# A change to a kernel

A Trainium2 kernel in raw Bass. Each change is traced through the code before it is run; then its result is given, and at the end why.

## The inputs

From the reference program:

~~~python
kernel_name = 'mk_conv_preact_d4_conv_nchw512_r2_edd2a7'
~~~

The reference program's inputs, by name, type and shape:

~~~text
x: float32 [8, 256, 32, 32]
L0_conv_in_w: float32 [256, 256]
L0_conv_in_b: float32 [256]
L0_conv_c1_w: float32 [128, 128]
L0_conv_c1_b: float32 [128]
L0_conv_c2_w: float32 [128, 128, 2, 2]
L0_conv_c2_b: float32 [128]
L0_conv_c3_w: float32 [128, 128, 2, 2]
L0_conv_c3_b: float32 [128]
L0_conv_out_w: float32 [256, 128]
L0_conv_out_b: float32 [256]
L0_conv_xw1: float32 [40, 128]
L0_conv_dtw1: float32 [128, 8]
L0_conv_dtb1: float32 [128]
L0_conv_Al1: float32 [128, 16]
L0_conv_Dv1: float32 [128]
L0_conv_g1: float32 [128]
L0_conv_be1: float32 [128]
L0_conv_xw2: float32 [40, 128]
L0_conv_dtw2: float32 [128, 8]
L0_conv_dtb2: float32 [128]
L0_conv_Al2: float32 [128, 16]
L0_conv_Dv2: float32 [128]
L0_conv_g2: float32 [128]
L0_conv_be2: float32 [128]
L0_conv_xw3: float32 [40, 128]
L0_conv_dtw3: float32 [128, 8]
L0_conv_dtb3: float32 [128]
L0_conv_Al3: float32 [128, 16]
L0_conv_Dv3: float32 [128]
L0_conv_g3: float32 [128]
L0_conv_be3: float32 [128]
L1_conv_qkv_w: float32 [768, 256]
L1_conv_qkv_b: float32 [768]
L1_conv_proj_w: float32 [256, 256]
L1_conv_proj_b: float32 [256]
L2_conv_wdw: float32 [4, 64, 1, 3, 3]
L2_conv_bdw: float32 [4, 64]
L2_conv_gdw: float32 [4, 64]
L2_conv_bedw: float32 [4, 64]
L2_conv_mdw: float32 [4, 64]
L2_conv_vdw: float32 [4, 64]
L2_conv_ws: float32 [4, 4, 1, 1]
L2_conv_bs: float32 [4]
L2_conv_gs: float32 [4]
L2_conv_bes: float32 [4]
L2_conv_ms: float32 [4]
L2_conv_vs: float32 [4]
L2_conv_wo: float32 [256, 256, 1, 1]
L2_conv_bo: float32 [256]
L2_conv_go: float32 [256]
L2_conv_beo: float32 [256]
L2_conv_mo: float32 [256]
L2_conv_vo: float32 [256]
L3_conv_w_qkv: float32 [256, 768]
L3_conv_b_qkv: float32 [768]
L3_conv_w_out: float32 [256, 256]
L3_conv_b_out: float32 [256]
L3_conv_gamma1: float32 [256]
L3_conv_beta1: float32 [256]
L3_conv_gamma2: float32 [256]
L3_conv_beta2: float32 [256]
~~~

## The kernel

This version passes the check below. Parts that the changes do not touch are left out, as marked.

~~~python
from contextlib import ExitStack
import concourse.bass as bass
from concourse import mybir
F32 = mybir.dt.float32
F32R = mybir.dt.float32r
ACT = mybir.ActivationFunctionType
ALU = mybir.AluOpType
AX = mybir.AxisListType
P = 128
B, C, HH, WW = 8, 256, 32, 32
L = HH * WW
CT = C // P
N = 512
NC = L // N
HEADS, DH = 8, 32
GH = 4
GROUPS = HEADS // GH
KT = L // P
D_IN, NST, R_DT = 128, 16, 8
DPG = P // NST
SG = D_IN // DPG
L2, L3 = L // 4, L // 16
W3 = L2 + L3
COLS = 2 * L + W3
PASS_AT = (0, L, 2 * L)
PASS_W = (L, L, W3)
# ... lines 27 to 32 left out
PHASES = GROUPS * NC
# ... lines 34 to 37 left out
PHASE_ROWS = sum(HALF_ROWS) // NC
POOL_SUMS = (0, 1, 2, 3, 5, 6)
DVE_SUMS = (0, 1, 2, 3, 4, 5, 6)
SMALL_U = 1.0 / 128
# ... lines 42 to 44 left out
WOFF, WTOT = {}, 0
# ... lines 46 to 58 left out
        self.sem, self.per = sem, per
    def __call__(self, b, k):
        return self.sem, b * self.per + k
def build(nc, x, wpack, vpack, w8, out):
    with ExitStack() as ctx:
        sb = lambda name, shape, dt=F32: ctx.enter_context(nc.sbuf_tensor(name, shape, dt))
        def sig(name, per):
            return Signal(ctx.enter_context(nc.semaphore(name)), per)
        sem = lambda name: ctx.enter_context(nc.semaphore(name))
        xin = sb("xin", [P, CT, L])
        xr = sb("xr", [P, CT, L])
        xg = sb("xg", [P, CT, L])
        W = sb("W", [P, WTOT])
        V = sb("V", [P, VTOT])
        W8 = sb("W8", [R_DT, 3, 2, P])
        Wd = sb("Wd", [P, 3, P])
# ... lines 75 to 90 left out
        mhalf = sb("mhalf", [P, 1])
# ... lines 92 to 101 left out
        PS = ctx.enter_context(nc.psum_tensor("PS", [P, 8, N], F32))
        with ExitStack() as over:
            so = lambda name, shape, dt=F32: over.enter_context(nc.sbuf_tensor(name, shape, dt))
            Brep = so("Brep", [P, COLS])
            Crep = so("Crep", [P, COLS])
            work = so("work", [P, 12, L])
            yv = so("yv", [P, 3, L])
            f1 = so("f1", [P, L])
            f23 = so("f23", [P, W3])
            dstk = so("dstk", [P, 2, COLS], F32R)
            ustk = so("ustk", [P, 2, COLS], F32R)
        with ExitStack() as over:
            so = lambda name, shape, dt=F32: over.enter_context(nc.sbuf_tensor(name, shape, dt))
# ... lines 115 to 121 left out
            mx = so("mx", [P, NC, PHASE_ROWS])
            mboth = so("mboth", [P, PHASE_ROWS])
            nm = so("nm", [PHASE_ROWS, 2, P], F32R)
        with ExitStack() as over:
            so = lambda name, shape, dt=F32: over.enter_context(nc.sbuf_tensor(name, shape, dt))
            br = so("br", [P, 2, L])
# ... lines 128 to 135 stand in the diff
        sq = PT[:, 0, :, :]
        rstd = PT[:, 1, :, :]
        w_in = W[:, WOFF["in_w"]:WOFF["in_w"] + 512].rearrange("p (k m) -> p k m", k=2)
        w_c1 = W[:, WOFF["c1"]:WOFF["c1"] + 128]
        w_c2 = W[:, WOFF["c2"]:WOFF["c2"] + 512].rearrange("p (k m) -> p k m", k=4)
        w_c3 = W[:, WOFF["c3"]:WOFF["c3"] + 512].rearrange("p (k m) -> p k m", k=4)
        w_xb = W[:, WOFF["xb"]:WOFF["xb"] + 384].rearrange("p (s m) -> p s m", s=3)
        w_xc = W[:, WOFF["xc"]:WOFF["xc"] + 384].rearrange("p (s m) -> p s m", s=3)
# ... lines 144 to 151 left out
        prepared = sem("prepared")
# ... lines 153 to 158 left out
        gn_xa, gn_xb = sig("gn_xa", 4), sig("gn_xb", 4)
        xp_ps, xp_sb = sig("xp_ps", 2), sig("xp_sb", 2)
        f1_ps, f1_sb = sig("f1_ps", 2), sig("f1_sb", 2)
        f2_ps, f2_sb = sig("f2_ps", 1), sig("f2_sb", 1)
        f3_ps, f3_sb = sig("f3_ps", 1), sig("f3_sb", 1)
        pre_ps, brep_ps, crep_ps = sig("pre_ps", 3), sig("brep_ps", 3), sig("crep_ps", 3)
# ... lines 165 to 173 stand in the diff
        dA_sb, dBx_sb = sig("dA_sb", 64), sig("dBx_sb", 48)
        scanned, hC_sb, y_ps = sig("scanned", 96), sig("hC_sb", 48), sig("y_ps", 12)
        y_sb = sig("y_sb", 6)
        lm_ps, lm_d, lm_sq, lv_ps = sig("lm_ps", 4), sig("lm_d", 4), sig("lm_sq", 4), sig("lv_ps", 4)
        lv_ln, lv_rs, ln_n = sig("lv_ln", 4), sig("lv_rs", 4), sig("ln_n", 4)
        levels = sig("levels", 10)
        z_ps, z_sb, gated = sig("z_ps", 2), sig("z_sb", 1), sig("gated", 1)
# ... lines 181 to 202 left out
        NPREP = 38
        def norm_job(k):
            return [(L, yv[:, 0, :], xg[:, 1, :], 0, 0), (L, yv[:, 1, :], xg[:, 1, :], 0, 0),
                    (W3, yv[:, 2, 0:W3], work[:, 2, 0:W3], 6, 4),
                    (W3, yv[:, 2, N:N + W3], work[:, 3, 0:W3], 7, 5)][k]
# ... lines 208 to 212 left out
        def _(sp):
# ... lines 214 to 219 left out
            def attention(b, a):
                for g in range(GROUPS):
                    n = 4 * a + 2 * g
                    def queries(j):
                        for blk, part in enumerate((0, 1, 0)):
# ... lines 225 to 230 left out
                    for j in range(GH):
                        for blk, part in enumerate((0, 0, 1)):
# ... lines 233 to 257 left out
        def _(pool):
# ... lines 259 to 268 left out
            step_(pool.affine_select(out=gv, in_=gv, compare_op=ALU.is_ge, fill=0.0, base=0,
                                     pattern=[[-8, 16], [0, 8]], channel_multiplier=1))
            step_(pool.affine_select(out=gv, in_=gv, compare_op=ALU.is_ge, fill=0.0, base=7,
                                     pattern=[[8, 16], [0, 8]], channel_multiplier=-1))
            step_(pool.memset(e8[:, :], 1.0))
            step_(pool.affine_select(out=e8[:, :], in_=e8[:, :], compare_op=ALU.is_ge, fill=0.0, base=0,
                                     pattern=[[-NST, DPG]], channel_multiplier=1))
            step_(pool.affine_select(out=e8[:, :], in_=e8[:, :], compare_op=ALU.is_ge, fill=0.0, base=NST - 1,
# ... lines 277 to 282 left out
                s4 = sel32[:, :, :].rearrange("p g (d n) -> p g d n", n=NST)
                step_(pool.affine_select(out=s4, in_=s4, compare_op=ALU.not_equal, fill=1.0, base=base,
                                         pattern=[[-8, 8], [-1, 8], [0, NST]], channel_multiplier=1))
            step_(pool.memset(mean128[:, :], 1.0 / 128))
            step_(pool.memset(mean256[:, :], 1.0 / 256))
            step_(pool.memset(ones32[:, :], 1.0))
# ... lines 289 to 318 stand in the diff
                        pool.wait_ge(*y_ps(b, (n - 6) // 4 + 1))
                    if n == 0:
# ... lines 321 to 326 stand in the diff
                    else:
                        pool.wait_ge(*scanned(b, 32 + 4 * (n - 32) + 4))
                        two = lambda t: t.rearrange("p (d w) -> p d w", d=2)[:, :, 0:W3]
                        pool.tensor_tensor(two(slot), two(h), Crep[:, None, at:at + W3].broadcast_to((P, 2, W3)),
                                           ALU.mult).then_inc(hC_sb.sem, 1)
                pool.wait_ge(*x_new(b, 4))
                one = ones32[96:98, 0:1].broadcast_to((2, HEADS * L))
                pool.tensor_tensor(KS[96:98, :, :].rearrange("p h n -> p (h n)"), one, one,
                                   ALU.mult).then_inc(ones_in.sem, 1)
                for a in range(2):
# ... lines 337 to 339 left out
                    for ph in range(PHASES - 1):
                        if ph == 2:
                            pool.wait_ge(*pv_ps(b, (PHASES * a + 1) * KT))
                        for k in range(1, len(POOL_SUMS)):
# ... lines 344 to 348 left out
                            pool.tensor_tensor(total, first, PT[:, i % 3, :, :], ALU.add).then_inc(sum_pool.sem, 1)
# ... lines 350 to 353 left out
        def _(act):
# ... lines 355 to 358 left out
            act.activation(Aneg[:, :], v("Al", 0, 3 * SG), ACT.Exp).then_inc(logged, 1)
            act.activation(tmp6, v("bn_v", 0, 6), ACT.Ln, bias=eps[:, :]).then_inc(logged, 1)
            act.wait_ge(logged, 2)
            act.activation(tmp6, tmp6, ACT.Exp, scale=-0.5).then_inc(logged, 1)
            def group_norm(b, s, X):
                act.wait_ge(*gn_gv(b, s + 1))
                act.activation(lnv, PS[:, 6, 0:2], ACT.Ln, scale=4.0 / L, bias=eps[:, :]).then_inc(gn_ln.sem, 1)
                act.wait_ge(*gn_ln(b, s + 1))
                act.activation(rs, lnv, ACT.Exp, scale=-0.5).then_inc(gn_rs.sem, 1)
                act.wait_ge(*gn_rs(b, s + 1))
                act.wait_ge(*gn_sh(b, s + 1))
                act.activation(xg[:, 1, :], X[:, 1, :], ACT.Identity, scale=rs[:, 1:2],
                               bias=sh[:, 1:2]).then_inc(gn_xb.sem, 1)
            def block0(b):
                for c in range(NC):
# ... lines 374 to 430 stand in the diff
                    act.activation(t, ybuf, ACT.Square).then_inc(lm_sq.sem, 1)
                def norm_roots(k):
                    w, ybuf, t, mb, vb = norm_job(k)
                    act.wait_ge(*lv_ps(b, k + 1))
                    src = PS[:, vb:vb + 2, :].rearrange("p a n -> p (a n)")[:, 0:w] if w > N else PS[:, vb, 0:w]
                    act.activation(t, src, ACT.Ln, bias=eps[:, :]).then_inc(lv_ln.sem, 1)
                    act.wait_ge(*lv_ln(b, k + 1))
                    act.activation(t, t, ACT.Exp, scale=-0.5).then_inc(lv_rs.sem, 1)
                act.wait_ge(*rests_in(b, 8))
                act.wait_ge(*rests_pool(b, 4))
                for n in range(3 * SG):
# ... lines 442 to 444 left out
                    dst = src = decay_of(n)
                    if ps < 2:
                        act.activation(dst, src, ACT.Exp, scale=Aneg[:, ps * SG + g:ps * SG + g + 1]).then_inc(dA_sb.sem, 1)
                    else:
                        act.activation(dst[:, 0:L2], src[:, 0:L2], ACT.Exp,
                                       scale=Aneg[:, SG + g:SG + g + 1]).then_inc(dA_sb.sem, 1)
                        act.activation(dst[:, L2:W3], src[:, L2:W3], ACT.Exp,
                                       scale=Aneg[:, 2 * SG + g:2 * SG + g + 1]).then_inc(dA_sb.sem, 1)
# ... lines 453 to 461 left out
            def chan_norm(b, s, X, gamma, beta):
# ... lines 463 to 467 left out
                for c in range(NC):
                    n = NC * s + c
                    act.wait_ge(*cv_ps(b, n + 1))
                    act.activation(rstd[:, c, :], PS[:, 2 + c, :], ACT.Ln, bias=eps[:, :]).then_inc(cv_ln.sem, 1)
                    act.wait_ge(*cv_ln(b, n + 1))
                    act.activation(rstd[:, c, :], rstd[:, c, :], ACT.Exp, scale=-0.5).then_inc(cv_rs.sem, 1)
                for c in range(NC):
                    n = NC * s + c
                    act.wait_ge(*cn_n(b, 2 * n + 2))
                    act.activation(X[:, 1, c * N:c * N + N], X[:, 1, c * N:c * N + N], ACT.Identity,
                                   scale=v(gamma, 1), bias=v(beta, 1)).then_inc(cn_xb.sem, 1)
            def attention(b, a):
                bq = ("qkv_b1", "qkv_b3")[a]
                for g in range(GROUPS):
                    for kind in range(2):
                        n = 2 * g + kind
                        act.wait_ge(*qk_ps(b, 4 * a + n + 1))
                        if g == 1:
                            for done in (stackedq, stackedk)[kind][0]:
                                act.wait_ge(*done(b, (a + 1) * 48))
                        src = PS[:, 2 * kind:2 * kind + 2, :].rearrange("p a n -> p (a n)")
                        act.activation(piece[:, kind, 0, :], src, ACT.Identity,
                                       bias=v(bq, 2 * kind + g)).then_inc(qk_head.sem, 1)
                for q in range(2):
                    act.wait_ge(*v_ps(b, 2 * a + q + 1))
                    act.activation(Vt[:, 4 * q:4 * q + 4, :].rearrange("p k c -> p (k c)"),
                                   PS[:, 2 * q:2 * q + 2, :].rearrange("p a n -> p (a n)"), ACT.Copy).then_inc(v_sb.sem, 1)
                def neg_max(ph):
# ... lines 496 to 499 left out
                    act.activation(nm[:, 0, :], PS[0:PHASE_ROWS, 6, 0:P], ACT.Copy, scale=-1.0).then_inc(nm_head.sem, 1)
                def reciprocals(j):
                    act.wait_ge(*pv_ps(b, (j + 1) * KT))
                    act.activation(lr[:, 0, :], PS[:, 1, :], ACT.Ln).then_inc(den_ln.sem, 1)
# ... lines 504 to 506 left out
                    act.activation(lr[:, 1, :], lr[:, 0, :], ACT.Exp, scale=-1.0).then_inc(den_rc.sem, 1)
                neg_max(0)
                for ph in range(PHASES):
                    for kt in range(KT):
# ... lines 511 to 513 left out
                        if i % (PHASES * KT) >= 3:
                            act.wait_ge(*pv_ps(b, i - 2))
                            done = summed(a, *divmod(i % (PHASES * KT) - 3, KT))
                            if done:
                                act.wait_ge(*(sum_pool, sum_dve)[done[0]](b, done[1]))
                        for pr in range(2):
                            act.wait_ge(*s_ps(b, 2 * i + pr + 1))
                            act.activation(PT[:, i % 3, 2 * pr:2 * pr + 2, :], PS[:, 2 + 2 * pr:4 + 2 * pr, :],
                                           ACT.Exp, scale=SCALE).then_inc(p_sb.sem, 1)
# ... lines 523 to 525 left out
            def block2(b):
                for t in range(2):
                    for c in range(NC):
                        n = 2 * t + c
                        act.wait_ge(*dw_ps(b, n + 1))
                        act.activation(br[:, t, c * N:c * N + N], PS[:, n, :], ACT.Relu, scale=binv[:, t:t + 1],
                                       bias=bbias[:, t:t + 1]).then_inc(dw_sb.sem, 1)
                for m in range(2):
                    for c in range(NC):
                        n = 2 * m + c
                        act.wait_ge(*mix_ps(b, n + 1))
                        act.activation(zm[:, m, c * N:c * N + N], PS[:, 4 + n, :], ACT.Relu, scale=binv[:, 2 + m:3 + m],
                                       bias=bbias[:, 2 + m:3 + m]).then_inc(mix_sb.sem, 1)
                for m in range(2):
                    for c in range(NC):
                        n = 2 * m + c
                        act.wait_ge(*o_ps(b, 8 + n + 1))
                        act.activation(rl[:, n, :], PS[:, n, :], ACT.Relu, scale=binv[:, 4 + m:5 + m],
                                       bias=bbias[:, 4 + m:5 + m]).then_inc(wo_sb.sem, 1)
# ... lines 545 to 561 left out
        def _(dve):
# ... lines 563 to 567 left out
            def prep(ins):
                nprep[0] += 1
                ins.then_inc(prepared, 1)
                dve.wait_ge(prepared, nprep[0])
            prep(dve.tensor_copy(sel[:, :, :], sel32[:, :, :]))
            prep(dve.tensor_scalar(Aneg[:, :], Aneg[:, :], -1.0, None, ALU.mult))
            prep(dve.tensor_tensor(binv[:, :], tmp6, v("bn_g", 0, 6), ALU.mult))
            prep(dve.tensor_tensor(bbias[:, :], v("bn_b", 0, 6), v("bn_m", 0, 6), ALU.subtract))
            prep(dve.tensor_tensor(bbias[:, :], bbias[:, :], binv[:, :], ALU.mult))
            prep(dve.tensor_tensor(bbias[:, :], bbias[:, :], v("bn_be", 0, 6), ALU.add))
            prep(dve.tensor_tensor(bes[:, 0:1], v("be", 0), v("be", 1), ALU.add))
            prep(dve.tensor_tensor(bes[:, 1:3], v("be", 1, 2), v("be", 1, 2), ALU.add))
            prep(dve.tensor_tensor(id2[:, :], ident[:, 0:64], ident[:, 64:128], ALU.add))
            for t in range(2):
                for tap in range(9):
                    prep(dve.tensor_scalar(DW[:, t, tap, :], ident[:, :], v("wdw", 9 * t + tap), None, ALU.mult))
                for o in range(4):
                    prep(dve.tensor_scalar(MX[:, t, 64 * o:64 * o + 64], id2[:, :], v("ws", 4 * t + o), None, ALU.mult))
            for s in range(3):
                dve.wait_ge(folded, s + 1)
                prep(dve.tensor_copy(Wd[:, s, :], PS[:, s, 0:P]))
# ... lines 589 to 595 left out
            def norm_sum(b, s):
                dve.wait_ge(*gn_st(b, 4 * s + 4))
                dve.tensor_reduce(msum, quarter[:, :, :, 1], AX.X, ALU.add).then_inc(gn_sum.sem, 1)
            def norm_squares(b, s):
                dve.wait_ge(*gn_gm(b, s + 1))
                dve.tensor_tensor(dev, quarter[:, :, :, 1], PS[:, 7, 0:2, None].broadcast_to((P, CT, 4)),
                                  ALU.subtract).then_inc(gn_dev.sem, 1)
                dve.wait_ge(*gn_dev(b, s + 1))
                dve.tensor_tensor(dd, dev, dev, ALU.mult).then_inc(gn_dd.sem, 1)
                dve.wait_ge(*gn_dd(b, s + 1))
                dve.scalar_tensor_tensor(out=dd, in0=dd, scalar=float(L // 4), in1=quarter[:, :, :, 2],
                                         op0=ALU.mult, op1=ALU.add).then_inc(gn_q.sem, 1)
                dve.wait_ge(*gn_q(b, s + 1))
                dve.tensor_reduce(m2, dd, AX.X, ALU.add).then_inc(gn_m2.sem, 1)
            def norm_apply(b, s, X):
                dve.wait_ge(*gn_rs(b, s + 1))
                dve.scalar_tensor_tensor(out=sh, in0=PS[:, 7, 0:2], scalar=-1.0, in1=rs, op0=ALU.mult,
                                         op1=ALU.mult).then_inc(gn_sh.sem, 1)
                dve.wait_ge(*gn_sh(b, s + 1))
                dve.tensor_scalar(xg[:, 0, :], X[:, 0, :], rs[:, 0:1], sh[:, 0:1], ALU.mult, ALU.add).then_inc(gn_xa.sem, 1)
            def group_norm(b, s, X):
                norm_sum(b, s)
                norm_squares(b, s)
                norm_apply(b, s, X)
            def block0(b):
# ... lines 621 to 679 stand in the diff
                    dve.wait_ge(*lm_ps(b, k + 1))
                    src = PS[:, mb:mb + 2, :].rearrange("p a n -> p (a n)") if w > N else PS[:, mb, 0:w]
                    dve.tensor_tensor(y, y, src, ALU.subtract).then_inc(lm_d.sem, 1)
                def scale(k):
                    w, y, t, mb, vb = norm_job(k)
                    dve.wait_ge(*lv_rs(b, k + 1))
                    dve.wait_ge(*lm_d(b, k + 1))
                    dve.tensor_tensor(y, y, t, ALU.mult).then_inc(ln_n.sem, 1)
# ... lines 688 to 692 left out
                def state_inputs(n):
                    ps, at, w = n // SG, PASS_AT[n // SG], PASS_W[n // SG]
# ... lines 695 to 697 left out
                    src = PS[:, 2:4, :].rearrange("p a n -> p (a n)")[:, 0:w]
                    dve.tensor_tensor(dBx_slot(n)[:, 0:w], src, Brep[:, at:at + w], ALU.mult).then_inc(dBx_sb.sem, 1)
                dve.wait_ge(*rests_pool(b, 4))
                state_inputs(0)
                for n in range(3 * SG):
                    ps = n // SG
                    dA, dBx, h = decay_of(n), dBx_slot(n), work[:, 4 + n % 2, :]
# ... lines 705 to 709 left out
                    if ps < 2:
                        dve.wait_ge(*dA_sb(b, n + 1))
                        if ps == 0:
                            dve.tensor_tensor_scan(h, dA, dBx, 0.0, ALU.mult, ALU.add).then_inc(scanned.sem, 1)
                        else:
                            dve.tensor_tensor_scan(h[:, ::-1], dA[:, ::-1], dBx[:, ::-1], 0.0, ALU.mult,
                                                   ALU.add).then_inc(scanned.sem, 1)
                    else:
                        dve.wait_ge(*dA_sb(b, 32 + 2 * (n - 32) + 2))
                        for a_, e_ in ((0, L2), (L2, W3)):
                            dve.tensor_tensor_scan(h[:, a_:e_], dA[:, a_:e_], dBx[:, a_:e_], 0.0, ALU.mult,
                                                   ALU.add).then_inc(scanned.sem, 1)
                            rev = slice(e_ - 1, a_ - 1 if a_ else None, -1)
                            rev_o = slice(N + e_ - 1, N + a_ - 1, -1)
                            dve.tensor_tensor_scan(h[:, rev_o], dA[:, rev], dBx[:, rev], 0.0, ALU.mult,
                                                   ALU.add).then_inc(scanned.sem, 1)
                    for k in range(2):
                        at0 = SG * (k + 1)
                        y = yv[:, k, :]
                        if n == at0 + Y_AT:
                            dve.wait_ge(*y_ps(b, 4 * k + 4))
                            dve.scalar_tensor_tensor(out=y, in0=f1[:, :], scalar=v("Dv", k),
                                                     in1=PS[:, 0:2, :].rearrange("p a n -> p (a n)"),
                                                     op0=ALU.mult, op1=ALU.add).then_inc(y_sb.sem, 1)
                        if n == at0 + CENTER_AT:
                            center(k)
                        if n == at0 + SCALE_AT:
                            scale(k)
                        if n == at0 + SCALE_AT + 2:
                            dve.wait_ge(*ln_n(b, k + 1))
                            if k == 0:
                                chain(dve.tensor_scalar(y, y, v("g", 0), bes[:, 0:1], ALU.mult, ALU.add))
                            else:
                                chain(dve.scalar_tensor_tensor(out=yv[:, 0, :], in0=y, scalar=v("g", 1), in1=yv[:, 0, :],
                                                               op0=ALU.mult, op1=ALU.add))
                dve.wait_ge(*y_ps(b, 12))
                for d in range(2):
                    for s, a_, e_ in ((1, 0, L2), (2, L2, W3)):
                        dve.scalar_tensor_tensor(out=yv[:, 2, d * N + a_:d * N + e_], in0=f23[:, a_:e_],
                                                 scalar=v("Dv", s), in1=PS[:, d, a_:e_], op0=ALU.mult,
                                                 op1=ALU.add).then_inc(y_sb.sem, 1)
# ... lines 751 to 772 left out
                dve.tensor_tensor(work[:, 11, :], y1, xg[:, 0, :], ALU.mult).then_inc(gated.sem, 1)
                for m in range(CT):
                    for c in range(NC):
# ... lines 776 to 778 left out
                        dve.scalar_tensor_tensor(out=xr[:, m, cs], in0=PS[:, n, :], scalar=v("out_b", m),
                                                 in1=xin[:, m, cs], op0=ALU.add, op1=ALU.add).then_inc(x_new.sem, 1)
# ... lines 781 to 783 left out
            def chan_norm(b, s, X, gamma, beta):
                for c in range(NC):
                    n = NC * s + c
                    dve.wait_ge(*cm_ps(b, n + 1))
                    for t in range(CT):
                        cs = slice(c * N, c * N + N)
                        dve.tensor_tensor(X[:, t, cs], X[:, t, cs], PS[:, c, :], ALU.subtract).then_inc(cm_d.sem, 1)
                for c in range(NC):
# ... lines 792 to 794 left out
                    for t in range(CT):
                        cs = slice(c * N, c * N + N)
                        dve.tensor_tensor(X[:, t, cs], X[:, t, cs], rstd[:, c, :], ALU.mult).then_inc(cn_n.sem, 1)
                    dve.wait_ge(*cn_n(b, 2 * n + 1))
                    dve.tensor_scalar(X[:, 0, cs], X[:, 0, cs], v(gamma, 0), v(beta, 0), ALU.mult,
                                      ALU.add).then_inc(cn_xa.sem, 1)
            def attention(b, a):
                bq = ("qkv_b1", "qkv_b3")[a]
                def rest(g, kind):
                    n = 2 * g + kind
                    dve.wait_ge(*qk_head(b, 4 * a + n + 1))
                    src = PS[:, 2 * kind:2 * kind + 2, :].rearrange("p a n -> p (a n)")
                    dve.scalar_tensor_tensor(out=piece[:, kind, 1, :], in0=src, scalar=v(bq, 2 * kind + g),
                                             in1=piece[:, kind, 0, :].bitcast(F32), op0=ALU.add,
                                             op1=ALU.subtract).then_inc(qk_rest.sem, 1)
                def row_max(n, cc):
                    at = n % PHASE_ROWS
# ... lines 812 to 820 left out
                def neg_max(ph):
                    dve.wait_ge(*nm_head(b, PHASES * a + ph + 1))
                    dve.scalar_tensor_tensor(out=nm[:, 1, :], in0=PS[0:PHASE_ROWS, 6, 0:P], scalar=-1.0,
                                             in1=nm[:, 0, :].bitcast(F32), op0=ALU.mult,
                                             op1=ALU.subtract).then_inc(nm_rest.sem, 1)
                def normalize(ph):
# ... lines 827 to 829 left out
                    dve.tensor_tensor(oT[:, g, cs], PS[:, 0, :], lr[:, 1, :], ALU.mult).then_inc(o_raw.sem, 1)
                    dve.wait_ge(*o_raw(b, j + 1))
                    dve.tensor_scalar(oT[:, g, cs], oT[:, g, cs], v(bq, 4 + g), None, ALU.add).then_inc(o_sb.sem, 1)
# ... lines 833 to 854 left out
                for k in range(1, len(DVE_SUMS)):
# ... lines 856 to 860 left out
                    dve.tensor_tensor(total, first, PT[:, i % 3, :, :], ALU.add).then_inc(sum_dve.sem, 1)
                normalize(ph)
            def residual(b, first, bias, between=None):
                for m in range(CT):
                    for c in range(NC):
# ... lines 866 to 868 left out
                        dve.scalar_tensor_tensor(out=xr[:, m, cs], in0=PS[:, n, :], scalar=v(bias, m),
                                                 in1=xr[:, m, cs], op0=ALU.add, op1=ALU.add).then_inc(x_new.sem, 1)
# ... lines 871 to 880 left out
            for b in range(B):
# ... lines 882 to 886 left out
                for m in range(CT):
                    for c in range(NC):
# ... lines 889 to 891 left out
                        dve.tensor_tensor(xr[:, m, cs], xr[:, m, cs], rl[:, n, :], ALU.add).then_inc(x_new.sem, 1)
# ... lines 893 to 897 left out
                for t in range(CT):
                    dve.wait_ge(*(cn_xa, cn_xb)[t](b, 2))
                    dve.tensor_tensor(xr[:, t, :], xr[:, t, :], xg[:, t, :], ALU.add).then_inc(x3n.sem, 1)
# ... lines 901 to 911 left out
        def _(pe):
# ... lines 913 to 916 left out
            pe.wait_ge(prepared, NPREP)
# ... lines 918 to 928 left out
            def linear(bank, w, m, X, c, done):
                for k in range(CT):
                    ins = pe.matmul(PS[:, bank, :], w[:, k, m * P:m * P + P], X[:, k, c * N:c * N + N],
                                    start=(k == 0), stop=(k == CT - 1))
                if done is not None:
                    ins.then_inc(done.sem, 1)
            def block0(b):
                for c in range(NC):
                    linear(c, w_in, 0, xg, c, xp_ps)
                for c in range(NC):
                    pe.wait_ge(*xp_sb(b, c + 1))
                    pe.matmul(PS[:, 2 + c, :], w_c1, yv[:, 0, c * N:c * N + N], start=True, stop=True).then_inc(f1_ps.sem, 1)
                pe.wait_ge(*f1_sb(b, 2))
                def coeff(ps, bank, w, done):
                    if ps < 2:
                        for c in range(NC):
                            ins = pe.matmul(PS[:, bank + c, :], w[:, ps, :], f1[:, c * N:c * N + N], start=True, stop=True)
                    else:
                        pe.matmul(PS[:, bank, 0:L2], w[:, 1, :], f23[:, 0:L2], start=True, stop=True)
                        ins = pe.matmul(PS[:, bank, L2:W3], w[:, 2, :], f23[:, L2:W3], start=True, stop=True)
                    ins.then_inc(done.sem, 1)
                coeff(0, 0, Wd, pre_ps)
                v1 = f1[:, :].rearrange("p (h i w j) -> p h i w j", i=2, w=WW // 2, j=2)
                for k in range(4):
                    ins = pe.matmul(PS[:, 4, 0:L2], w_c2[:, k, :], v1[:, :, k // 2, :, k % 2], start=(k == 0), stop=(k == 3))
                ins.then_inc(f2_ps.sem, 1)
                coeff(0, 2, w_xb, brep_ps)
                pe.wait_ge(*f2_sb(b, 1))
                v2 = f23[:, 0:L2].rearrange("p (h i w j) -> p h i w j", i=2, w=WW // 4, j=2)
                for k in range(4):
                    ins = pe.matmul(PS[:, 5, 0:L3], w_c3[:, k, :], v2[:, :, k // 2, :, k % 2], start=(k == 0), stop=(k == 3))
                ins.then_inc(f3_ps.sem, 1)
# ... lines 961 to 978 stand in the diff
                    if q == 4:
                        pe.wait_ge(*y_sb(b, 1))
                    if q == 8:
                        pe.wait_ge(*y_sb(b, 2))
                    for j in range(4):
                        hc = work[:, 6 + (4 * q + j) % 6, :]
                        src = hc[:, c * N:c * N + N] if ps < 2 else hc[:, c * N:c * N + W3]
                        ins = pe.matmul(PS[32 * j:32 * j + 32, c, 0:N if ps < 2 else W3], ysel[:, q % 4, :], src,
# ... lines 987 to 994 left out
                        ins = pe.matmul(PS[:, mb + c, 0:wc], mean128[:, :], ybuf[:, c * N:c * N + wc], start=True, stop=True)
                    ins.then_inc(lm_ps.sem, 1)
                def level_variances(k):
                    w, ybuf, t, mb, vb = norm_job(k)
                    pe.wait_ge(*lm_sq(b, k + 1))
                    for c in range((w + N - 1) // N):
# ... lines 1001 to 1009 stand in the diff
                    ps, at, w = n // SG, PASS_AT[n // SG], PASS_W[n // SG]
                    g = scan_group(n)
                    if n % SG == 0:
                        pe.wait_ge(*rests_in(b, (2, 4, 8)[ps]))
                        pe.wait_ge(*rests_pool(b, (2, 4, 4)[ps]))
                    for kind, (stk, done) in enumerate(((ustk, u_ps), (dstk, d_ps))):
# ... lines 1016 to 1020 left out
                        for c in range((w + N - 1) // N):
                            wc = min(N, w - c * N)
                            ins = pe.matmul(PS[:, slot + c, 0:wc], sel[:, g % 8, :], stk[:, g // 8, at + c * N:at + c * N + wc],
                                            start=True, stop=True)
                        ins.then_inc(done.sem, 1)
# ... lines 1026 to 1046 left out
                for m in range(CT):
                    for c in range(NC):
                        pe.matmul(PS[:, 2 * m + c, :], w_out[:, m * P:m * P + P], work[:, 11, c * N:c * N + N],
# ... lines 1050 to 1061 left out
            def attention(b, a, X):
                wq, kd = w_qkv[a], 96
                def project_qk(g, kind, c):
                    linear(2 * kind + c, wq, 2 * kind + g, X, c, qk_ps if c == NC - 1 else None)
# ... lines 1066 to 1183 left out
            def block2(b):
                for t in range(2):
                    for c in range(NC):
                        n = 2 * t + c
                        top = c * (HH // NC)
                        for hh, (ky, kx), (y0, y1, x0, x1), first, last in windows(t, c):
                            dy, dx = (ky - 1) * RATES[2 * t + hh], (kx - 1) * RATES[2 * t + hh]
                            dst = PS[64 * hh:64 * hh + 64, n, :].rearrange("p (h w) -> p h w", w=WW)[:, y0 - top:y1 - top, x0:x1]
                            src = xg[:, t, :].rearrange("p (h w) -> p h w", w=WW)[:, y0 + dy:y1 + dy, x0 + dx:x1 + dx]
# ... lines 1193 to 1248 left out
        for hh in range(2):
# ... lines 1250 to 1301 left out
~~~

## The check

Each version is built for the chip and then run in the instruction-level simulator with its race detector on. The run must end, and the outputs must be finite and agree with the reference within bounds. A version can fail by a data race, a semaphore race, a deadlock, NaN or inf, wrong values, a read of memory that it has not written, or a refusal by the build. The simulator fills memory that was never written with NaN and refuses most reads of bytes that still belong to an earlier tile. The race detector takes semaphore waits and drains, with what follows from them, as order. Queue order serves between TensorE's matmuls and transposes, except in the row-tile case below; on another engine it does not order a compute instruction's write after an earlier compute instruction's read, whatever the distance. It also counts as data races, when nothing orders them, two engines on one PSUM bank and 32-partition quadrant, reads included; two matmuls from different row tiles of one tiling mode into one bank and quadrant; and two Pool instructions in which different Q7 cores both read or both write the same 16 partitions, the cores being counted from each operand's start partition. A wait on an engine's compute instruction covers its earlier compute instructions. Most reads of SBUF or PSUM bytes last written under another tensor's name are refused, padding included.

## Change 1, to the kernel above

~~~diff
--- before.py
+++ after.py
@@ -128,8 +128,14 @@
             zm = so("zm", [P, 2, L])
             rl = so("rl", [P, 4, N])
         acc = piece.rearrange("p a b n -> p (a b n)").bitcast(F32).rearrange("p (s j n) -> p s j n", s=2, j=GH)
-        pair = lambda a, e: lambda ps: (work[:, a, :], yv[:, e, :])[ps % 2][:, 0:PASS_W[ps]]
-        cut_of, dl_of, ux_of = pair(6, 2), pair(7, 0), pair(8, 1)
+        triple = lambda a, e, s, k: lambda ps: (a, e, work[:, s, k * W3:k * W3 + W3])[ps]
+        pos_of, ln_of, one_of = (triple(work[:, a, :], work[:, e, :], 0, k) for k, (a, e) in enumerate(((4, 5), (2, 3), (9, 6))))
+        poly_of = triple(work[:, 10, :], work[:, 7, :], 1, 0)
+        small_of = triple(work[:, 11, :], work[:, 11, :], 1, 1)
+        ux_of = triple(work[:, 8, :], yv[:, 1, :], 1, 2)
+        dl_bank = (0, 6, 0)
+        dl_of = lambda ps: (PS[:, dl_bank[ps]:dl_bank[ps] + 2, :].rearrange("p a n -> p (a n)") if ps < 2
+                            else PS[:, dl_bank[ps], 0:W3])
         decay_of = lambda n: PS[:, 4 + 2 * (n % 2):6 + 2 * (n % 2), :].rearrange("p a n -> p (a n)")
         dBx_slot = lambda n: (work[:, 2, :], work[:, 3, :], yv[:, 2, :])[n % 3]
         sel32 = work[:, 0, :].rearrange("p (g m) -> p g m", g=8)
@@ -165,9 +171,9 @@
         brep_sb, crep_sb = sig("brep_sb", 3), sig("crep_sb", 3)
         sp_abs, sp_pos, sp_exp, sp_one = sig("sp_abs", 4), sig("sp_pos", 4), sig("sp_exp", 3), sig("sp_one", 3)
         sp_ln, sp_cut, sp_sum = sig("sp_ln", 3), sig("sp_cut", 3), sig("sp_sum", 3)
-        sp_q, sp_qu, sp_poly, sp_big, sp_one_of = (sig(n, 3) for n in ("sp_q", "sp_qu", "sp_poly", "sp_big", "sp_one_of"))
-        step, stepx, stepx_short = sig("step", 3), sig("stepx", 2), sig("stepx_short", 1)
-        heads_d, heads_u = sig("heads_d", 8), sig("heads_u", 4)
+        sp_q, sp_qu, sp_poly, sp_small, sp_one_of = (sig(n, 3) for n in ("sp_q", "sp_qu", "sp_poly", "sp_small", "sp_one_of"))
+        step, stepx = sig("step", 3), sig("stepx", 3)
+        heads_d, heads_u = sig("heads_d", 6), sig("heads_u", 6)
         rests_in = sig("rests_in", 8)
         rests_pool = sig("rests_pool", 4)
         d_ps, u_ps = sig("d_ps", 48), sig("u_ps", 48)
@@ -289,30 +295,13 @@
             step_(pool.memset(eps[:, :], 1e-5))
             step_(pool.memset(mhalf[:, :], -0.5))
             def sample(b):
-                def rests(ps):
+                for ps in range(2):
                     at, w = PASS_AT[ps], PASS_W[ps]
-                    pool.wait_ge(*(sp_qu(b, 2) if ps == 0 else stepx(b, 2)))
                     pool.wait_ge(*heads_u(b, 2 * ps + 2))
                     for hh in range(2):
-                        if hh == 1:
-                            pool.wait_ge(*rests_pool(b, 2 * ps + 1))
                         r, ro = slice(64 * hh, 64 * hh + 64), slice(64 - 64 * hh, 128 - 64 * hh)
                         pool.tensor_tensor(ustk[ro, hh, at:at + w], ux_of(ps)[r, :], ustk[r, hh, at:at + w].bitcast(F32),
                                            ALU.subtract).then_inc(rests_pool.sem, 1)
-                for ps in range(2):
-                    at, w = PASS_AT[ps], PASS_W[ps]
-                    tu, qu = work[:, ps % 2, 0:w], work[:, 10, 0:w]
-                    pool.wait_ge(*sp_q(b, ps + 1))
-                    pool.tensor_tensor(qu, qu, tu, ALU.mult).then_inc(sp_qu.sem, 1)
-                    if ps >= 1:
-                        rests(ps - 1)
-                    if ps >= 1:
-                        pool.wait_ge(*rests_pool(b, 2 * ps))
-                    pool.wait_ge(*step(b, ps + 1))
-                    pool.wait_ge(*f1_sb(b, 2))
-                    pool.tensor_tensor(ux_of(ps), dl_of(ps), f1[:, :], ALU.mult).then_inc(stepx.sem, 1)
-                rests(1)
-                pool.wait_ge(*rests_pool(b, 4))
                 for n in range(3 * SG):
                     ps, at = n // SG, PASS_AT[n // SG]
                     if n >= 6:
@@ -321,6 +310,8 @@
                         pool.wait_ge(*crep_sb(b, 3))
                     slot = work[:, 6 + n % 6, :]
                     h = work[:, 4 + n % 2, :]
+                    if n == 0:
+                        pool.wait_ge(*rests_pool(b, 4))
                     if ps < 2:
                         pool.wait_ge(*scanned(b, n + 1))
                         pool.tensor_tensor(slot, h, Crep[:, at:at + L], ALU.mult).then_inc(hC_sb.sem, 1)
@@ -374,57 +365,73 @@
                     act.wait_ge(*xp_ps(b, c + 1))
                     act.activation(yv[:, 0, c * N:c * N + N], PS[:, c, :], ACT.Identity,
                                    bias=v("in_b", 0)).then_inc(xp_sb.sem, 1)
+                parts = lambda ps: ((0, PASS_W[ps], ps),) if ps < 2 else ((0, L2, 1), (L2, W3, 2))
+                n_parts = (1, 2, 4)
+                def magnitude(ps):
+                    dl, pos = dl_of(ps), pos_of(ps)
+                    act.wait_ge(*pre_ps(b, ps + 1))
+                    for a_, e_, s in parts(ps):
+                        act.activation(pos[:, a_:e_], dl[:, a_:e_], ACT.Relu, bias=v("dtb", s)).then_inc(sp_pos.sem, 1)
+                    for a_, e_, s in parts(ps):
+                        act.activation(dl[:, a_:e_], dl[:, a_:e_], ACT.Abs, bias=v("dtb", s)).then_inc(sp_abs.sem, 1)
+                def decayed(ps):
+                    act.wait_ge(*sp_abs(b, n_parts[ps]))
+                    act.activation(dl_of(ps), dl_of(ps), ACT.Exp, scale=-1.0).then_inc(sp_exp.sem, 1)
+                def quadratic(ps):
+                    act.wait_ge(*sp_exp(b, ps + 1))
+                    act.activation(poly_of(ps), dl_of(ps), ACT.Identity, scale=1.0 / 3, bias=mhalf[:, :]).then_inc(sp_q.sem, 1)
+                def logarithm(ps):
+                    act.activation(one_of(ps), dl_of(ps), ACT.Identity, bias=1.0).then_inc(sp_one.sem, 1)
+                    act.activation(ln_of(ps), dl_of(ps), ACT.Ln, bias=1.0).then_inc(sp_ln.sem, 1)
+                def coefficient(ps, dst, src_ps, done, bank):
+                    at, w = PASS_AT[ps], PASS_W[ps]
+                    act.wait_ge(*src_ps(b, ps + 1))
+                    src = PS[:, bank:bank + 2, :].rearrange("p a n -> p (a n)") if ps < 2 else PS[:, bank, 0:W3]
+                    act.activation(dst[:, at:at + w], src, ACT.Copy).then_inc(done.sem, 1)
+                def head_of_step(ps):
+                    at, w = PASS_AT[ps], PASS_W[ps]
+                    act.wait_ge(*stepx(b, ps + 1))
+                    for hh in range(2):
+                        r = slice(64 * hh, 64 * hh + 64)
+                        act.activation(dstk[r, hh, at:at + w], dl_of(ps)[r, :], ACT.Copy).then_inc(heads_d.sem, 1)
                 def head_of_input(ps):
                     at, w = PASS_AT[ps], PASS_W[ps]
                     act.wait_ge(*stepx(b, ps + 1))
                     for hh in range(2):
                         r = slice(64 * hh, 64 * hh + 64)
                         act.activation(ustk[r, hh, at:at + w], ux_of(ps)[r, :], ACT.Copy).then_inc(heads_u.sem, 1)
-                for ps in range(3):
-                    at, w = PASS_AT[ps], PASS_W[ps]
-                    tu, tl = work[:, ps % 2, 0:w], work[:, 2 + ps % 2, 0:w]
-                    act.wait_ge(*pre_ps(b, ps + 1))
-                    if ps == 2:
-                        act.wait_ge(*step(b, 1))
-                    if ps < 2:
-                        src = PS[:, (0, 6)[ps]:(0, 6)[ps] + 2, :].rearrange("p a n -> p (a n)")
-                        act.activation(tu, src, ACT.Abs, bias=v("dtb", ps)).then_inc(sp_abs.sem, 1)
-                    else:
-                        act.activation(tu[:, 0:L2], PS[:, 4, 0:L2], ACT.Abs, bias=v("dtb", 1)).then_inc(sp_abs.sem, 1)
-                        act.activation(tu[:, L2:W3], PS[:, 4, L2:W3], ACT.Abs, bias=v("dtb", 2)).then_inc(sp_abs.sem, 1)
-                    for a_, e_, bias in (((0, w, v("dtb", ps)),) if ps < 2 else ((0, L2, v("dtb", 1)), (L2, W3, v("dtb", 2)))):
-                        if ps < 2:
-                            act.activation(work[:, 4 + ps, :], src, ACT.Relu, bias=bias).then_inc(sp_pos.sem, 1)
-                        else:
-                            act.activation(work[:, 4, a_:e_], PS[:, 4, a_:e_], ACT.Relu, bias=bias).then_inc(sp_pos.sem, 1)
-                    if ps == 0:
-                        act.wait_ge(*f2_ps(b, 1))
-                        act.activation(f23[:, 0:L2], PS[:, 4, 0:L2], ACT.Identity, bias=v("c2_b")).then_inc(f2_sb.sem, 1)
-                    act.wait_ge(*sp_abs(b, (1, 2, 4)[ps]))
-                    act.activation(tu, tu, ACT.Exp, scale=-1.0).then_inc(sp_exp.sem, 1)
-                    act.wait_ge(*sp_exp(b, ps + 1))
-                    if ps == 2:
-                        act.wait_ge(*sp_sum(b, 1))
-                    act.activation(tl, tu, ACT.Ln, bias=1.0).then_inc(sp_ln.sem, 1)
-                    if ps == 0:
-                        act.wait_ge(*f3_ps(b, 1))
-                        act.activation(f23[:, L2:W3], PS[:, 5, 0:L3], ACT.Identity, bias=v("c3_b")).then_inc(f3_sb.sem, 1)
-                    if ps >= 1:
-                        act.wait_ge(*sp_cut(b, ps))
-                        act.wait_ge(*sp_poly(b, ps))
-                    act.activation(work[:, 9, 0:w], tu, ACT.Identity, bias=1.0).then_inc(sp_one.sem, 1)
-                    act.activation(work[:, 10, 0:w], tu, ACT.Identity, scale=1.0 / 3, bias=mhalf[:, :]).then_inc(sp_q.sem, 1)
-                    for dst, src_ps, done, bank in ((Brep, brep_ps, brep_sb, (2, 0, 6)), (Crep, crep_ps, crep_sb, (4, 2, 0))):
-                        act.wait_ge(*src_ps(b, ps + 1))
-                        src = PS[:, bank[ps]:bank[ps] + 2, :].rearrange("p a n -> p (a n)")[:, 0:w]
-                        act.activation(dst[:, at:at + w], src, ACT.Copy).then_inc(done.sem, 1)
-                    if ps == 1:
-                        head_of_input(0)
+                magnitude(0)
+                act.wait_ge(*f2_ps(b, 1))
+                act.activation(f23[:, 0:L2], PS[:, 4, 0:L2], ACT.Identity, bias=v("c2_b")).then_inc(f2_sb.sem, 1)
+                decayed(0)
+                quadratic(0)
+                act.wait_ge(*f3_ps(b, 1))
+                act.activation(f23[:, L2:W3], PS[:, 5, 0:L3], ACT.Identity, bias=v("c3_b")).then_inc(f3_sb.sem, 1)
+                logarithm(0)
+                coefficient(0, Brep, brep_ps, brep_sb, 2)
+                coefficient(0, Crep, crep_ps, crep_sb, 4)
+                magnitude(1)
+                decayed(1)
+                quadratic(1)
+                logarithm(1)
+                coefficient(1, Brep, brep_ps, brep_sb, 2)
+                head_of_step(0)
+                head_of_input(0)
+                coefficient(1, Crep, crep_ps, crep_sb, 4)
+                magnitude(2)
+                decayed(2)
+                quadratic(2)
+                logarithm(2)
+                head_of_step(1)
+                coefficient(2, Brep, brep_ps, brep_sb, 1)
+                coefficient(2, Crep, crep_ps, crep_sb, 4)
+                head_of_input(1)
                 act.wait_ge(*z_ps(b, 2))
                 act.activation(xg[:, 0, :], PS[:, 2:4, :].rearrange("p a n -> p (a n)"), ACT.Silu,
                                bias=v("in_b", 1)).then_inc(z_sb.sem, 1)
                 act.preload_act_table_set("natural_log_exp_and_others")
-                head_of_input(1)
+                head_of_step(2)
+                head_of_input(2)
                 def norm_squares(k):
                     w, ybuf, t, mb, vb = norm_job(k)
                     act.wait_ge(*lm_d(b, k + 1))
@@ -621,59 +628,57 @@
                 for c in range(NC):
                     dve.wait_ge(*f1_ps(b, c + 1))
                     dve.tensor_scalar(f1[:, c * N:c * N + N], PS[:, 2 + c, :], v("c1_b"), None, ALU.add).then_inc(f1_sb.sem, 1)
-                for ps in range(3):
-                    at, w = PASS_AT[ps], PASS_W[ps]
-                    tu, tl = work[:, ps % 2, 0:w], work[:, 2 + ps % 2, 0:w]
-                    pos, cut, dl = work[:, 4 + ps % 2, 0:w], cut_of(ps), dl_of(ps)
-                    one, qu, big = work[:, 9, 0:w], work[:, 10, 0:w], work[:, 11, 0:w]
-                    dve.wait_ge(*sp_exp(b, ps + 1))
-                    dve.tensor_scalar(big, tu, SMALL_U, None, ALU.is_ge).then_inc(sp_big.sem, 1)
+                def below(ps):
+                    poly, dl = poly_of(ps), dl_of(ps)
+                    dve.wait_ge(*sp_q(b, ps + 1))
                     dve.wait_ge(*sp_one(b, ps + 1))
-                    dve.scalar_tensor_tensor(out=cut, in0=one, scalar=-1.0, in1=tu, op0=ALU.add,
+                    dve.wait_ge(*sp_ln(b, ps + 1))
+                    dve.tensor_scalar(small_of(ps), dl, SMALL_U, None, ALU.is_lt).then_inc(sp_small.sem, 1)
+                    dve.tensor_tensor(poly, poly, dl, ALU.mult).then_inc(sp_qu.sem, 1)
+                def steps(ps):
+                    poly, dl, ux = poly_of(ps), dl_of(ps), ux_of(ps)
+                    dve.wait_ge(*sp_qu(b, ps + 1))
+                    dve.scalar_tensor_tensor(out=poly, in0=poly, scalar=1.0, in1=dl, op0=ALU.add,
+                                             op1=ALU.mult).then_inc(sp_poly.sem, 1)
+                    dve.scalar_tensor_tensor(out=dl, in0=one_of(ps), scalar=-1.0, in1=dl, op0=ALU.add,
                                              op1=ALU.subtract).then_inc(sp_cut.sem, 1)
                     dve.wait_ge(*sp_cut(b, ps + 1))
-                    dve.tensor_tensor(cut, tl, cut, ALU.subtract).then_inc(sp_sum.sem, 1)
-                    if ps == 2:
-                        dve.wait_ge(*sp_q(b, 3))
-                        dve.tensor_tensor(qu, qu, tu, ALU.mult).then_inc(sp_qu.sem, 1)
-                    dve.wait_ge(*sp_qu(b, ps + 1))
-                    if ps == 1:
-                        dve.wait_ge(*f1_ps(b, 2))
-                    if ps == 2:
-                        dve.wait_ge(*stepx(b, 1))
-                    dve.scalar_tensor_tensor(out=dl, in0=qu, scalar=1.0, in1=tu, op0=ALU.add,
-                                             op1=ALU.mult).then_inc(sp_poly.sem, 1)
-                    dve.wait_ge(prepared, NPREP)
-                    dve.wait_ge(*sp_big(b, ps + 1))
+                    dve.tensor_tensor(dl, ln_of(ps), dl, ALU.subtract).then_inc(sp_sum.sem, 1)
+                    dve.wait_ge(*sp_small(b, ps + 1))
                     dve.wait_ge(*sp_sum(b, ps + 1))
                     dve.wait_ge(*sp_poly(b, ps + 1))
-                    dve.copy_predicated(dl, big.bitcast(mybir.dt.int32), cut).then_inc(sp_one_of.sem, 1)
+                    dve.copy_predicated(dl, small_of(ps).bitcast(mybir.dt.int32), poly).then_inc(sp_one_of.sem, 1)
                     dve.wait_ge(*sp_pos(b, (1, 2, 4)[ps]))
                     dve.wait_ge(*sp_one_of(b, ps + 1))
-                    dve.tensor_tensor(dl, dl, pos, ALU.add).then_inc(step.sem, 1)
+                    dve.tensor_tensor(dl, dl, pos_of(ps), ALU.add).then_inc(step.sem, 1)
                     dve.wait_ge(*step(b, ps + 1))
-                    for hh in range(2):
-                        r = slice(64 * hh, 64 * hh + 64)
-                        dve.tensor_copy(dstk[r, hh, at:at + w], dl[r, :]).then_inc(heads_d.sem, 1)
+                    if ps == 0:
+                        dve.wait_ge(*f1_sb(b, 2))
+                    if ps == 2:
+                        dve.wait_ge(*f3_sb(b, 1))
+                    dve.tensor_tensor(ux, dl, f1[:, :] if ps < 2 else f23[:, :], ALU.mult).then_inc(stepx.sem, 1)
+                def rests(ps):
+                    at, w = PASS_AT[ps], PASS_W[ps]
                     dve.wait_ge(*heads_d(b, 2 * ps + 2))
                     for hh in range(2):
                         r, ro = slice(64 * hh, 64 * hh + 64), slice(64 - 64 * hh, 128 - 64 * hh)
-                        dve.tensor_tensor(dstk[ro, hh, at:at + w], dl[r, :], dstk[r, hh, at:at + w].bitcast(F32),
+                        dve.tensor_tensor(dstk[ro, hh, at:at + w], dl_of(ps)[r, :], dstk[r, hh, at:at + w].bitcast(F32),
                                           ALU.subtract).then_inc(rests_in.sem, 1)
-                    if ps == 2:
-                        ux = ux_of(2)
-                        dve.wait_ge(*rests_pool(b, 2))
-                        dve.wait_ge(*f3_sb(b, 1))
-                        dve.tensor_tensor(ux, dl, f23[:, :], ALU.mult).then_inc(stepx_short.sem, 1)
-                        dve.wait_ge(*stepx_short(b, 1))
-                        for hh in range(2):
-                            r = slice(64 * hh, 64 * hh + 64)
-                            dve.tensor_copy(ustk[r, hh, at:at + w], ux[r, :]).then_inc(heads_d.sem, 1)
-                        dve.wait_ge(*heads_d(b, 8))
-                        for hh in range(2):
-                            r, ro = slice(64 * hh, 64 * hh + 64), slice(64 - 64 * hh, 128 - 64 * hh)
-                            dve.tensor_tensor(ustk[ro, hh, at:at + w], ux[r, :], ustk[r, hh, at:at + w].bitcast(F32),
-                                              ALU.subtract).then_inc(rests_in.sem, 1)
+                below(0)
+                steps(0)
+                below(1)
+                rests(0)
+                steps(1)
+                below(2)
+                steps(2)
+                rests(1)
+                rests(2)
+                dve.wait_ge(*heads_u(b, 6))
+                for hh in range(2):
+                    r, ro = slice(64 * hh, 64 * hh + 64), slice(64 - 64 * hh, 128 - 64 * hh)
+                    dve.tensor_tensor(ustk[ro, hh, PASS_AT[2]:COLS], ux_of(2)[r, :], ustk[r, hh, PASS_AT[2]:COLS].bitcast(F32),
+                                      ALU.subtract).then_inc(rests_in.sem, 1)
+                dve.wait_ge(prepared, NPREP)
                 dve.wait_ge(*brep_sb(b, 3))
                 def center(k):
                     w, y, t, mb, vb = norm_job(k)
@@ -961,18 +966,18 @@
                 coeff(1, 6, Wd, pre_ps)
                 pe.wait_ge(*f3_sb(b, 1))
                 coeff(0, 4, w_xc, crep_ps)
-                pe.wait_ge(*sp_abs(b, 1))
-                pe.wait_ge(*sp_pos(b, 1))
-                coeff(1, 0, w_xb, brep_ps)
                 pe.wait_ge(*brep_sb(b, 1))
-                coeff(1, 2, w_xc, crep_ps)
+                coeff(1, 2, w_xb, brep_ps)
                 pe.wait_ge(*crep_sb(b, 1))
-                coeff(2, 4, Wd, pre_ps)
-                pe.wait_ge(*sp_abs(b, 2))
-                pe.wait_ge(*sp_pos(b, 2))
-                coeff(2, 6, w_xb, brep_ps)
+                coeff(1, 4, w_xc, crep_ps)
+                pe.wait_ge(*rests_in(b, 2))
+                coeff(2, 0, Wd, pre_ps)
+                coeff(2, 1, w_xb, brep_ps)
                 pe.wait_ge(*brep_sb(b, 2))
-                coeff(2, 0, w_xc, crep_ps)
+                for c in range(NC):
+                    linear(2 + c, w_in, 1, xg, c, z_ps)
+                pe.wait_ge(*crep_sb(b, 2))
+                coeff(2, 4, w_xc, crep_ps)
                 def sum_states(q, c):
                     ps = q // 4
                     pe.wait_ge(*hC_sb(b, 4 * q + 4))
@@ -1001,9 +1006,6 @@
                         wc = min(N, w - c * N)
                         ins = pe.matmul(PS[:, vb + c, 0:wc], mean128[:, :], t[:, c * N:c * N + wc], start=True, stop=True)
                     ins.then_inc(lv_ps.sem, 1)
-                pe.wait_ge(*crep_sb(b, 2))
-                for c in range(NC):
-                    linear(2 + c, w_in, 1, xg, c, z_ps)
                 pe.wait_ge(*crep_sb(b, 3))
                 pe.wait_ge(*z_sb(b, 1))
                 for n in range(3 * SG):
~~~

### Trace

1. The diff, hunk by hunk.
- Aliases: `pair` becomes `triple`. For ps 0, 1: `pos` is work 4, 5; `ln` work 2, 3; `one` work 9, 6; `poly` work 10, 7; `small` work 11, 11; `ux` work 8, yv 1. For ps 2: W3=320-wide strips of work 0 (pos, ln, one) and work 1 (poly, small, ux). `dl` moves to PSUM banks 0-1, 6-7, 0.
- Signals: `sp_small`, `stepx` 3, `heads_d` 6, `heads_u` 6; `stepx_short` is gone.
- Pool: the `qu` and `ux` products leave; the rests of ps 0, 1 stay; a `rests_pool` wait appears at n == 0.
- Act: softplus is rewritten in place in PSUM, and step heads are added.
- DVE: `below`, `steps` and `rests` in a fixed order.
- PE: the banks of coefficients are reassigned, and z is issued earlier.

2. Strip widths: L2=256, L3=64, W3=320; three strips need 960 of 1024 columns, so they fit. COLS=2368, and `PASS_AT[2]:COLS` is 320 wide. Signal counts per batch: sp_pos and sp_abs 1+1+2=4; heads_d 6; heads_u 6; stepx 3; rests_in 3×2+2=8; rests_pool 4. All match their `per`.

3. PE order and PSUM, ps 0. `coeff(0, 0, Wd)` writes banks 0-1 after `f1_sb` 2, which implies both `xp_sb`. f2 goes in bank 4, `coeff(0, 2, w_xb)` in banks 2-3 (read by the f1 adds, finished by `f1_sb` 2), f3 in bank 5, `coeff(1, 6, Wd)` in banks 6-7, then crep 0 in 4-5 after `f3_sb`. The f3 copy follows the f2 copy on Act, and `f2_sb` was waited on too. `coeff(1, 2, w_xb)` waits `brep_sb` 1 and `coeff(1, 4, w_xc)` waits `crep_sb` 1. Those banks close.

4. `coeff(2, 0, Wd)` and `coeff(2, 1, w_xb)` reuse banks 0 and 1 after `rests_in(b, 2)`. Do all readers of dl(0) precede that? DVE's `rests(0)` waits `heads_d` 2, so Act's dstk copies are done. Act's `quadratic` and `logarithm` precede in Act order, which a wait on a later Act instruction covers. Bank 0 closes.

5. Now bank 0 and bank 1 during ps 2. PE writes bank 0, then bank 1, separate banks. `magnitude(2)` reads bank 0 after `pre_ps` 3; the w_xb matmuls write only bank 1. Act's `coefficient(2, Brep, ..., 1)` reads bank 1 while DVE may work on dl(2) in bank 0. No shared bank.

6. z goes in banks 2-3 after `brep_sb(b, 2)`; Act's Silu waits `z_ps` 2. crep 2 in bank 4 waits `crep_sb` 2, whose copy follows on Act the two head calls. No cycle yet: PE needs `rests_in` 2 before pre 2, DVE needs heads_d 2 from Act, and Act issues that after `coefficient(1, Brep)`, which needs brep 1, issued by PE before. Closed.

7. Deadlock trace. Act: magnitude(1) needs pre 2, early. `logarithm(1)` needs nothing from DVE; `head_of_step(0)` needs `stepx` 1, from DVE `steps(0)`, which needs ps 0 only. DVE `below(1)` needs sp_ln 2, which Act issues before head_of_step(0). `rests(0)` needs heads_d 2. `steps(1)` then gives stepx 2. Act `magnitude(2)` needs pre 3, which follows `rests_in` 2. `logarithm(2)` precedes `head_of_step(1)`; DVE `below(2)` gets what it needs, `steps(2)` gives stepx 3, and `rests(1)` needs heads_d 4. Everything advances.

8. In-place races in bank 0. `logarithm(0)` reads dl after the `sp_exp` wait in `quadratic`. DVE's `below` waits sp_q, sp_one and sp_ln, so Act has ended its reads of these banks before DVE touches them. `steps` writes `poly` reading dl, then the cut writes dl. Is the write of dl ordered after the `sp_poly` instruction's read and `sp_small`'s read of dl? The rule given is that, off TensorE, queue order does not order a write after an earlier read, whatever the distance.
   - `sp_small` then `sp_qu` are issued; `steps` waits `sp_qu`, which covers the earlier `sp_small`.
   - Then `sp_poly` is issued: it reads `poly` and dl, and writes `poly`.
   - Next, with nothing between, the cut reads `one` and dl and writes `out=dl`.
   - The wait on `sp_poly` stands only after the subtraction `sp_sum`; `dve.wait_ge(*sp_cut(...))` comes after the cut has been issued.

   So `in1=dl` of `sp_poly` is read with no wait before dl is overwritten.

9. Similar on Act: `magnitude` issues Relu reading dl into pos, then Abs writing dl in place. No wait on `sp_pos` stands between them, though Relu reads the bytes that Abs overwrites. For ps 2 the two Relu parts precede the two Abs parts; the disjoint column ranges do not help, since Relu part s and Abs part s share columns. The same write-after-read, twice over. `decayed` waits sp_abs, and `quadratic` waits sp_exp, so later Act steps are ordered.

10. Could another wait supply that order? The Abs instruction follows Relu directly inside `magnitude`, with only `pre_ps` waited before both. On DVE the lines between the two `scalar_tensor_tensor` calls are none. The Trainium skill describes the strict FIFO queues of these engines and a start-to-start DRAIN on VectorE; its VectorE page warns that the DRAIN is not a visibility fence and does not make a same-engine read-after-write safe. The check states the detector's rule directly, so the order is missing there.

11. Remaining places. ux(1) in yv 1 is written after `f1_sb` 2; work 0 and 1 hold ps 2 strips and share none with ps 0, 1. `small` in work 11 is rewritten by `below(1)` after `steps(0)` has waited `sp_one_of` and `step`, so its predicated read is complete. DVE instructions each take at most one PSUM tensor input in `steps`: `poly`, `one`, `ln`, `pos` and `small` are in SBUF. The `copy_predicated` output and `rests` likewise. Pool's `rests` use only SBUF `ux` and `ustk`, legal. PSUM writes are fp32. DVE `sp_cut` reads and writes the same dl in place within one instruction, elementwise.

12. Weighing: the waits make progress, the banks are separated across engines, and operands look legal. The unordered write-after-read pairs are met on every schedule: first Act's Relu then Abs on banks 0-1 for batch 0, and then DVE's `sp_poly` then `sp_cut`. Values would probably be right in queue order, but the detector is expected to report a data race.

Verdict before the run: it fails with a data race (chance of passing: 7 in 100).

### Result

The version passed the check. It also gave the right result on a Trainium2 chip.

## Why change 1 passed

A near version failed with a data race:

~~~text
PsumBankConflict: PSUM bank conflict (core 0): Activation READ(PS) and the earlier DVE READ(PS) both use PSUM bank 0, partitions 0-31, and nothing orders them: the earlier instruction is DVE instruction #52 and engine Activation is only synchronized with DVE instructions through #51.
Prior Instruction I-9414 : DVE TensorScalarPtr wait:S[sp_exp]>=1 out=[dt.float32@work_set+11264:[[12288, 128], [1, 1024]]] in=[dt.float32@PS_set:[[4096, 128], [1, 1024]], 0.0078125] op0=AluOpType.is_lt reverse0=False op1=AluOpType.bypass reverse1=False apply_transpose=False is_tensor_scalar_addr=False is_scalar_tensor_tensor=False is_tensor_tensor_scan=False negate_second_output=False  update:S[sp_small]++1
[cut]
~~~

From that version to this one (the hunks that bear on the fault; 2 others are left out):

~~~diff
--- before.py
+++ after.py
@@ -391,5 +391,5 @@
                 def head_of_step(ps):
                     at, w = PASS_AT[ps], PASS_W[ps]
-                    act.wait_ge(*step(b, ps + 1))
+                    act.wait_ge(*stepx(b, ps + 1))
                     for hh in range(2):
                         r = slice(64 * hh, 64 * hh + 64)
@@ -629,25 +629,24 @@
                     dve.wait_ge(*f1_ps(b, c + 1))
                     dve.tensor_scalar(f1[:, c * N:c * N + N], PS[:, 2 + c, :], v("c1_b"), None, ALU.add).then_inc(f1_sb.sem, 1)
-                for ps in range(3):
-                    at, w = PASS_AT[ps], PASS_W[ps]
-                    dl, small_u, poly, ux = dl_of(ps), small_of(ps), poly_of(ps), ux_of(ps)
-                    dve.wait_ge(*sp_exp(b, ps + 1))
-                    dve.tensor_scalar(small_u, dl, SMALL_U, None, ALU.is_lt).then_inc(sp_small.sem, 1)
+                def below(ps):
+                    poly, dl = poly_of(ps), dl_of(ps)
                     dve.wait_ge(*sp_q(b, ps + 1))
+                    dve.wait_ge(*sp_one(b, ps + 1))
+                    dve.wait_ge(*sp_ln(b, ps + 1))
+                    dve.tensor_scalar(small_of(ps), dl, SMALL_U, None, ALU.is_lt).then_inc(sp_small.sem, 1)
                     dve.tensor_tensor(poly, poly, dl, ALU.mult).then_inc(sp_qu.sem, 1)
+                def steps(ps):
+                    poly, dl, ux = poly_of(ps), dl_of(ps), ux_of(ps)
                     dve.wait_ge(*sp_qu(b, ps + 1))
                     dve.scalar_tensor_tensor(out=poly, in0=poly, scalar=1.0, in1=dl, op0=ALU.add,
                                              op1=ALU.mult).then_inc(sp_poly.sem, 1)
-                    dve.wait_ge(*sp_one(b, ps + 1))
-                    dve.wait_ge(*sp_ln(b, ps + 1))
                     dve.scalar_tensor_tensor(out=dl, in0=one_of(ps), scalar=-1.0, in1=dl, op0=ALU.add,
                                              op1=ALU.subtract).then_inc(sp_cut.sem, 1)
                     dve.wait_ge(*sp_cut(b, ps + 1))
                     dve.tensor_tensor(dl, ln_of(ps), dl, ALU.subtract).then_inc(sp_sum.sem, 1)
-                    dve.wait_ge(prepared, NPREP)
                     dve.wait_ge(*sp_small(b, ps + 1))
                     dve.wait_ge(*sp_sum(b, ps + 1))
                     dve.wait_ge(*sp_poly(b, ps + 1))
-                    dve.copy_predicated(dl, small_u.bitcast(mybir.dt.int32), poly).then_inc(sp_one_of.sem, 1)
+                    dve.copy_predicated(dl, small_of(ps).bitcast(mybir.dt.int32), poly).then_inc(sp_one_of.sem, 1)
                     dve.wait_ge(*sp_pos(b, (1, 2, 4)[ps]))
                     dve.wait_ge(*sp_one_of(b, ps + 1))
~~~

Softplus now keeps `dl_of(ps)` in PSUM, where Act and DVE both use it. By the check's rule and the Trainium skill's PSUM page, two engines on one bank and quadrant collide even when both only read.

The easiest break is where DVE starts on the bank. Act's `quadratic` and `logarithm` read dl after `sp_exp`. The near version let DVE's `ALU.is_lt` start on `sp_exp` too. The message prints that instruction with `wait:S[sp_exp]>=1`, `ALU`-style `op0=AluOpType.is_lt` and `update:S[sp_small]++1`, against an Activation read of bank 0, partitions 0-31. The Act instruction is cut off; likely it is one of those reads.

Here `below` waits `sp_q`, `sp_one` and `sp_ln` before `is_lt`, so Act's three reads are finished first.

The way back is closed by `act.wait_ge(*stepx(b, ps + 1))` in `head_of_step`. DVE's last dl read of `steps` is the multiply that increments `stepx`; the near version waited only for `step`, before that read (that pair alone: not run). `rests` then waits `heads_d(b, 2 * ps + 2)`, and `coeff(2, 0, Wd, pre_ps)` waits `rests_in` 2 before bank 0 is rewritten.

The trace in hindsight. Steps 8, 9 and 10 decided wrongly. They took `sp_poly` then the cut with `out=dl`, and Relu then Abs in `magnitude`, as unordered, from the check's sentence that queue order does not order a write after an earlier read. Both pairs stand in the passing version, and no race was reported.

Why the detector accepts them is not shown. Likely it matters that Abs and the cut each read the very bytes they overwrite, a feature the steps noted only in passing. The near diff keeps `sp_poly` then the cut as well; its waits in between are on Act's signals, and the printed message names another pair.

Step 10 also leaned on the DRAIN warning: the VectorE page measured reads after writes, not this case.

Step 8 did close the true risk with `sp_q`, `sp_one` and `sp_ln`. Step 7 used `stepx` only for progress, not for the bank.

To carry over. When a shared intermediate moves into PSUM, list every read of it by each engine and check that each handover waits for the other engine's last read of that bank, not only for the value's producer.
